# Slot schedule of the last tile's tail stages in the software-pipelined attention and feed-forward loop (tile_behind)

A Trainium2 kernel in raw Bass, reviewed for correctness before it was run.

## The reference

~~~python
import numpy as np
import jax
import jax.numpy as jnp
def _softmax(x, axis=-1):
    return jax.nn.softmax(x, axis=axis)
def _gelu(x):
    return jax.nn.gelu(x, approximate=True)
def _silu(x):
    return jax.nn.silu(x)
def _sigmoid(x):
    return jax.nn.sigmoid(x)
def _layernorm(x, axis=-1, eps=1e-05):
    m = jnp.mean(x, axis=axis, keepdims=True)
    v = jnp.var(x, axis=axis, keepdims=True)
    return (x - m) / jnp.sqrt(v + eps)
def _scatter_add(tgt, idx, src, axis=0):
    return tgt.at[idx].add(src)
def _segment_sum(src, seg, n):
    return jax.ops.segment_sum(src, seg, n)
kernel_name = 'mk_lm_tower_d1_tok_ids2048_r4_6b1248'
def setup_inputs(seed: int=0):
    np.random.seed(seed)
    _w = jnp.asarray
    def _rec_inputs():
        import jax
        import jax.numpy as jnp
        _rk = jax.random.key(seed)
        x = jax.random.randint(jax.random.fold_in(_rk, 1), (4, 1024), 0, 168, jnp.int32)
        return x
    x = _rec_inputs()
    def _L0_tok_setup():
        import jax, jax.numpy as jnp
        import numpy as np
        NUM_SLOTS = 168
        NUM_CATS = 512
        BATCH, SEQ = (128, 200)
        key = jax.random.key(seed)
        k1, k2 = jax.random.split(key)
        inputs_hour = jax.random.randint(k1, (BATCH, SEQ), 0, NUM_SLOTS)
        catid_time_matrix = jax.random.normal(k2, (NUM_SLOTS, NUM_CATS), dtype=jnp.float32)
        return {'inputs_hour': inputs_hour, 'catid_time_matrix': catid_time_matrix}
    _L0_tok_all = _L0_tok_setup()
    _L0_tok_in = {k: v for k, v in _L0_tok_all.items() if k in ('catid_time_matrix',)}
    del _L0_tok_all
    def _L0_attn_setup():
        import jax, jax.numpy as jnp
        import numpy as np
        import math
        NUM_HEADS = 16
        key = jax.random.key(seed)
        ks = jax.random.split(key, 5)
        B, S, D = (2, 512, 512)
        scale = 1.0 / math.sqrt(D)
        return {'x': jax.random.normal(ks[0], (B, S, D), dtype=jnp.float32), 'Wq': jax.random.normal(ks[1], (D, D), dtype=jnp.float32) * scale, 'Wk': jax.random.normal(ks[2], (D, D), dtype=jnp.float32) * scale, 'Wv': jax.random.normal(ks[3], (D, D), dtype=jnp.float32) * scale, 'Wp': jax.random.normal(ks[4], (D, D), dtype=jnp.float32) * scale}
    _L0_attn_all = _L0_attn_setup()
    _L0_attn_in = {k: v for k, v in _L0_attn_all.items() if k in ('Wq', 'Wk', 'Wv', 'Wp')}
    del _L0_attn_all
    def _L0_ffn_setup():
        import jax, jax.numpy as jnp
        import numpy as np
        B, S, D_IN, D_OUT = (4, 512, 512, 512)
        EPS = 1e-10
        key = jax.random.key(seed)
        kx, kw, kb = jax.random.split(key, 3)
        x = jax.random.normal(kx, (B, S, D_IN), dtype=jnp.float32)
        weight = jax.random.normal(kw, (D_OUT, D_IN), dtype=jnp.float32) * 0.02
        bias = jax.random.normal(kb, (D_OUT,), dtype=jnp.float32) * 0.02
        return {'x': x, 'weight': weight, 'bias': bias}
    _L0_ffn_all = _L0_ffn_setup()
    _L0_ffn_in = {k: v for k, v in _L0_ffn_all.items() if k in ('weight', 'bias')}
    del _L0_ffn_all
    return {'x': x, 'L0_tok_catid_time_matrix': _L0_tok_in['catid_time_matrix'], 'L0_attn_Wq': _L0_attn_in['Wq'], 'L0_attn_Wk': _L0_attn_in['Wk'], 'L0_attn_Wv': _L0_attn_in['Wv'], 'L0_attn_Wp': _L0_attn_in['Wp'], 'L0_ffn_weight': _L0_ffn_in['weight'], 'L0_ffn_bias': _L0_ffn_in['bias']}
def reference(x, L0_tok_catid_time_matrix, L0_attn_Wq, L0_attn_Wk, L0_attn_Wv, L0_attn_Wp, L0_ffn_weight, L0_ffn_bias):
    import jax
    import jax.numpy as jnp
    def _L0_tok_ref(inputs_hour, catid_time_matrix):
        import jax, jax.numpy as jnp
        import numpy as np
        NUM_SLOTS = 168
        NUM_CATS = 512
        BATCH, SEQ = (128, 200)
        probs = jax.nn.softmax(catid_time_matrix, axis=1)
        return probs[inputs_hour]
    def _L0_attn_ref(x, Wq, Wk, Wv, Wp):
        import jax, jax.numpy as jnp
        import numpy as np
        import math
        NUM_HEADS = 16
        B, S, D = x.shape
        H = NUM_HEADS
        hd = D // H
        q = (x @ Wq.T).reshape(B, S, H, hd).transpose(0, 2, 1, 3)
        k = (x @ Wk.T).reshape(B, S, H, hd).transpose(0, 2, 1, 3)
        v = (x @ Wv.T).reshape(B, S, H, hd).transpose(0, 2, 1, 3)
        scores = jnp.einsum('bhqd,bhkd->bhqk', q, k) / jnp.sqrt(jnp.asarray(hd, x.dtype))
        causal = jnp.triu(jnp.ones((S, S), dtype=bool), k=1)
        scores = jnp.where(causal, -jnp.inf, scores)
        attn = jax.nn.softmax(scores, axis=-1)
        out = jnp.einsum('bhqk,bhkd->bhqd', attn, v)
        out = out.transpose(0, 2, 1, 3).reshape(B, S, D)
        return out @ Wp.T
    def _L0_ffn_ref(x, weight, bias):
        import jax, jax.numpy as jnp
        import numpy as np
        B, S, D_IN, D_OUT = (4, 512, 512, 512)
        EPS = 1e-10
        scale = jnp.mean(jnp.abs(weight))
        w_t = jnp.clip(jnp.round(weight / (scale + EPS)), -1.0, 1.0)
        w_ste = weight + jax.lax.stop_gradient(w_t * scale - weight)
        return jnp.einsum('bsi,oi->bso', x, w_ste) + bias
    h = _L0_tok_ref(x, L0_tok_catid_time_matrix)
    h = h + _L0_attn_ref(_layernorm(h, axis=-1), L0_attn_Wq, L0_attn_Wk, L0_attn_Wv, L0_attn_Wp)
    h = h + _L0_ffn_ref(_layernorm(h, axis=-1), L0_ffn_weight, L0_ffn_bias)
    return h
_drawn_inputs = setup_inputs
def setup_inputs(seed=0):
    import zlib
    import numpy as np
    out = dict(_drawn_inputs(seed))
    spreads = {}
    factors = {}
    for name, (base, spread) in spreads.items():
        noise = np.random.default_rng([zlib.crc32(name.encode()), seed]).standard_normal(out[name].shape)
        drawn = base * np.exp(spread * noise) if base else spread * noise
        out[name] = jnp.asarray(drawn.astype(out[name].dtype))
    for name, factor in factors.items():
        out[name] = (out[name] * factor).astype(out[name].dtype)
    return out
~~~

## The kernel before

This version passed the check below.

Parts that the change does not touch are left out, as marked.

~~~python
from contextlib import ExitStack
import concourse.bass as bass
from concourse import mybir
ALU = mybir.AluOpType
ACT = mybir.ActivationFunctionType
AX = mybir.AxisListType
F32 = mybir.dt.float32
F16 = mybir.dt.float16
BF16 = mybir.dt.bfloat16
I32 = mybir.dt.int32
U32 = mybir.dt.uint32
ABSMAX = bass.bass_isa.ReduceOp.absmax
RADD = bass.bass_isa.ReduceOp.add
P = 128
LN_EPS = 1e-5
QUANT_EPS = 1e-10
NEG = -1e30
EXPONENT = 0x7F800000
X_SCALE = 1024.0
def lm_tower_kernel(nc, ids, table, wq_t, wk_t, wv_t, wp_t, wf_t, bias, out, probs_dram):
    B, S = ids.shape
    T, D = table.shape
    H = 16
    HD = D // H
    TB = T - P
    NT = B * S // P
    TPB = S // P
    PAIRS = NT // 2
    KC = D // P
    HG = 3
    NG = -(-H // HG)
    SLOTS = 2 * NG
    UH = 4
    GU = H // UH
    heads = [list(range(HG * g, min(HG * g + HG, H))) for g in range(NG)]
    HB0 = HG * (NG // 2)
    V1 = HD + 1
    LW, LT, LA = 1, 3, 4
    O_AT = (LA + NG - 1, LA + NG)
    OT_AT = O_AT[1] + 2
    OL_AT = OT_AT + 1
    H_AT = {OL_AT + 1: range(0, 6), OL_AT + 2: range(6, 12)}
    N_AT = OL_AT + 3
    ST_AT = N_AT + 1
    XN_AT = ST_AT + 1
    XT_AT = XN_AT + 1
    XL_AT = XT_AT + 1
    Y_AT = {XL_AT + 1: range(0, 4), XL_AT + 2: range(4, 8)}
    B_AT = XL_AT + 1
    OUT_AT = XL_AT + 3
    BY_DVE = ()
    WP_AT = (0, 6)
    COUNTS_BEFORE_Q = 10
    MASK_AT = ((1, 0), (1, 2), (2, 0))
    KLO_BY_POOL = [(2, 2), (2, 3), (3, 0), (3, 1), (3, 2), (3, 3)]
    COUNTS_AHEAD = 8
    G_AT = (7, 8, 10, 11)
    PEELED = 3
    INV_SQRT = float(HD) ** -0.5
    ctx = ExitStack()
    with ctx:
        def sb(name, shape, dt):
            return ctx.enter_context(nc.sbuf_tensor(name, shape, dt))
        def sem(name):
            return ctx.enter_context(nc.semaphore(name))
        def pb(name):
            return ctx.enter_context(nc.psum_tensor(name, [P, 512], F32))
        tbl = sb("tbl", [P, 2, D], F32)
        wq = sb("wq", [P, KC, D], F32)
        wk = sb("wk", [P, KC, D], F32)
        wv = sb("wv", [P, KC, D], F32)
        wp = sb("wp", [P, KC, D], F32)
        wf = sb("wf", [P, KC, D], F32)
        ids_row = sb("ids_row", [P, B * S], I32)
        ids_col = sb("ids_col", [P, NT], I32)
        bias_b = sb("bias_b", [P, D], F32)
        id_free = sb("id_free", [P, T], F32)
        id_part = sb("id_part", [P, 2], F32)
        ident = sb("ident", [P, P], F32)
        ident16 = sb("ident16", [P, P], BF16)
        tri = sb("tri", [P, P], F16)
        ones16 = sb("ones16", [P, P], F16)
        neg_half = sb("neg_half", [P, 2], F32)
        nmax = sb("nmax", [P, 2], F32)
        esum = sb("esum", [P, 2], F32)
        rsum = sb("rsum", [P, 2], F32)
        probs = sb("probs", [P, 2, D], F32)
        st0 = sb("st0", [P, 2, 6], F32)
        mv0 = sb("mv0", [P, 2, 2], F32)
        var0 = sb("var0", [P, 2], F32)
        rstd0 = sb("rstd0", [P, 2], F32)
        lnt = sb("lnt", [P, 2, D], F32)
        lnt_t = sb("lnt_t", [P, KC, T], F32)
        amax = sb("amax", [P, 4, 2], F32)
        gmax = sb("gmax", [P, 4, 2], F32)
        kmax = sb("kmax", [P, 4], F32)
        kmag = sb("kmag", [P, 4], F32)
        power = sb("power", [P, 4], F32)
        upinv = sb("upinv", [P, 4], F32)
        up = sb("up", [P, 4], F32)
        down = sb("down", [P, 2], F32)
        downs = sb("downs", [P, 2], F32)
        qs = sb("qs", [P, 2, D], F32)
        qstack = sb("qstack", [P, 2, H, 2, HD], F16)
        ks = sb("ks", [P, KC, T], F32)
        khi = sb("khi", [P, KC, T], F16)
        klo = sb("klo", [P, KC, T], F16)
        kstack = sb("kstack", [P, H, T], F16)
        v_a = sb("v_a", [P, H, V1], F32)
        v_b = sb("v_b", [TB, H, V1], F32)
        v_rest = sb("v_rest", [HG * TB, NG, HG * V1], F32)
        packed = ids_row[:].bitcast(F16).rearrange("p (w c n) -> p w c n", w=4, c=KC)
        wp_hi, wp_lo, wneg, wtern = (packed[:, i] for i in range(4))
        wabs = sb("wabs", [P, 1], F32)
        wsum = sb("wsum", [P, 1], F32)
        thr = sb("thr", [P, 4], F32)
        oh_row = sb("oh_row", [P, 2, B * S], F16)
        oh_col = sb("oh_col", [P, B, TPB, T], F16)
        oh_sum = sb("oh_sum", [P, B, TPB, T], F16)
        count = sb("count", [P, NT, T], F32)
        mask = sb("mask", [P, NT, T], BF16)
        mask_now = sb("mask_now", [P, 2, T], BF16)
        NW, NWT = 3, 3
        qx = sb("qx", [P, GU, 2, 2 * P], F16)
        q4 = sb("q4", [P, H, 2 * P], F16)
        nb = sb("nb", [P, 4, HG], F32)
        count_now = sb("count_now", [P, 2, T], F32)
        W = sb("W", [P, NW, HG, T], F32)
        WC = sb("WC", [P, NW, HG * T], F32)
        WT = sb("WT", [P, NWT, 4, P], F32)
        rden = sb("rden", [P, 2, H], F32)
        o32 = wk[:, 0:2, :]
        parts = oh_sum[:].rearrange("p b c t -> p (b c t)")[:, 0:8 * D].rearrange(
            "p (w s c i) -> p w s c i", w=4, s=2, c=KC)
        o_hi, o_lo, x_hi, x_lo = (parts[:, i] for i in range(4))
        prow = lnt
        prow_id = sb("prow_id", [P, 2], I32)
        h2 = wv[:, 2:4, :]
        h2b = tbl
        st = sb("st", [P, 2, 6], F32)
        mv = sb("mv", [P, 2, 2], F32)
        vs = sb("vs", [P, 2], F32)
        rstd = sb("rstd", [P, 2], F32)
        xn = wk[:, 2:4, :]
        y = wv[:, 0:2, :]
        sc = [pb("sc0"), pb("sc1")]
        ring = [pb("ring0"), pb("ring1")]
        av = [pb("av0"), pb("av1")]
        tl = [pb("tl0"), pb("tl1")]
        s_tbl, s_ids_row, s_ids_col, s_bias = sem("tbl_in"), sem("ids_row_in"), sem("ids_col_in"), sem("bias_in")
        s_wq, s_wk, s_wv, s_wp, s_wf = (sem(f"w{n}_in") for n in "qkvpf")
        s_const, s_zero, s_nmax, s_exp0, s_rsum = (sem(n) for n in ("const_set", "zero_set", "nmax_set", "exp0_done", "rsum_set"))
        s_probs, s_pdram, s_st0, s_var0, s_rstd0, s_lnt = (sem(n) for n in ("probs_set", "probs_stored", "st0_set", "var0_set", "rstd0_set", "lnt_set"))
        s_lntt_ps, s_lntt, s_q_ps, s_k_ps, s_v_ps = (sem(n) for n in ("lntT_psum", "lntT_set", "q_psum", "k_psum", "v_psum"))
        s_amax, s_gmax, s_kmax, s_up, s_downs, s_down = (sem(n) for n in ("amax_set", "gmax_set", "kmax_set", "up_set", "downs_set", "down_set"))
        s_qs, s_qhi, s_qlo = (sem(n) for n in ("qs_set", "qhi_set", "qlo_set"))
        s_ks, s_khi, s_klo, s_kst, s_kst_pool = (sem(n) for n in ("ks_set", "khi_set", "klo_set", "kstack_in", "kstack_in_by_pool"))
        s_va, s_vb, s_vrest = (sem(n) for n in ("va_set", "vb_set", "vrest_in"))
        s_wphi, s_wplo = (sem(n) for n in ("wphi_set", "wplo_set"))
        s_wabs, s_wsum, s_thr, s_wneg, s_wtern = (sem(n) for n in ("wabs_set", "wsum_set", "thr_set", "wneg_set", "wtern_set"))
        s_ohrow, s_ohcol, s_ohsum, s_cnt_ps, s_cnt, s_mask = (sem(n) for n in ("ohrow_set", "ohcol_set", "ohsum_set", "count_psum", "count_set", "mask_set"))
        s_ring_zero, s_ring_in, s_ring_out = sem("ring_zero"), sem("ring_filled"), sem("ring_evacuated")
        s_score, s_nb, s_e = (sem(n) for n in ("scores_ready", "shift_ready", "exp_ready"))
        s_wpool, s_wdve = sem("weighted_by_pool"), sem("weighted_by_dve")
        s_q4 = [sem(f"q4_in{u}") for u in range(GU)]
        s_av, s_now, s_mnow = sem("attended"), sem("count_now_set"), sem("mask_now_set")
        s_rden, s_o, s_ot, s_ohi, s_olo = (sem(n) for n in ("rden_set", "o_ready", "oT_psum", "ohi_ready", "olo_ready"))
        s_h, s_h2, s_st, s_mv, s_vs, s_rstd, s_h2b = (sem(n) for n in ("h_psum", "h2_ready", "stats_ready", "meanvar_ready", "varscaled", "rstd_ready", "h2b_ready"))
        s_xn, s_xt, s_xhi, s_xlo, s_y, s_out = (sem(n) for n in ("xn_ready", "xT_psum", "xhi_ready", "xlo_ready", "y_psum", "out_ready"))
        s_pid, s_prow, s_store = sem("prow_id_set"), [sem("prow_in0"), sem("prow_in1")], [sem("stored0"), sem("stored1")]
        probs_rows = probs_dram
        out_rows = out.rearrange("b (n p) d -> (b n p) d", p=P)
        ids_flat = ids.rearrange("b s -> (b s)")
        def known(p):
            return p.__class__ is int
        def group_behind(p, j, lag):
            back = (j - lag) // SLOTS
            q, jj = p + back, (j - lag) % SLOTS
            if known(p) and not 0 <= q < PAIRS:
                return None
            return q, jj
        def tile_behind(p, j, at):
            if (j - at) % NG:
                return None
            d = (j - at) // NG
            q, s = p + d // 2, d % 2
            if known(p) and not 0 <= q < PAIRS:
                return None
            return q, s
        def gkey(p, j, more=0):
            return p * SLOTS + (j + more)
        def nkey(p, s, more=0):
            return p * 2 + (s + more)
        def wait(eng, s, value):
            if not known(value) or value > 0:
                eng.wait_ge(s, value)
        assert all(G_AT[u] > NG + (UH * u + UH - 1) // HG - 1 for u in range(GU))
        def units_after(j):
            return [u for u in range(GU) if G_AT[u] == j]
        def by_dve(jj):
            return jj % NG in BY_DVE
        DVE_SLOTS = [jj for jj in range(SLOTS) if by_dve(jj)]
        POOL_SLOTS = [jj for jj in range(SLOTS) if not by_dve(jj)]
        def wait_weighted(eng, q, jj):
            if by_dve(jj):
                eng.wait_ge(s_wdve, (q * len(DVE_SLOTS) + (DVE_SLOTS.index(jj) + 1)) * 2)
            else:
                eng.wait_ge(s_wpool, (q * len(POOL_SLOTS) + (POOL_SLOTS.index(jj) + 1)) * 2)
        uses = []
        for j in range(SLOTS):
            uses.append(("t", j))
            uses += [("g", u) for u in units_after(j)]
        PER_PAIR = len(uses)
        def ring_index(p, kind, i):
            if known(p) and p < 0:
                return i
            at = uses.index((kind, i))
            if known(p) and p >= PAIRS - 1:
                lost = (GU if p == PAIRS else 0) + sum(k == "g" for k, _ in uses[:at]) * (p == PAIRS - 1)
                return GU - LT + PER_PAIR * p + at - lost
            return p * PER_PAIR + (GU - LT + at)
        def ring_bank(kind, i):
            return (GU - LT + uses.index((kind, i))) % 2
        def ring_of_group(p, j):
            return ring_index(p + (j + LT) // SLOTS, "t", (j + LT) % SLOTS)
        assert PER_PAIR % 2 == 0
        def bank_at(p, kind, i):
            if known(p):
                return ring[ring_index(p, kind, i) % 2]
            return ring[ring_bank(kind, i)]
        def weight(eng, ops, q, jj, c, done):
            n = len(heads[jj % NG])
            eng.wait_ge(s_e, gkey(q, jj, 1))
            if not known(q) or gkey(q, jj) >= NW:
                eng.wait_ge(s_ring_in, ring_of_group(q + (jj - NW) // SLOTS, (jj - NW) % SLOTS) + 1)
            w = W[:, jj % NW, 0:n, :]
            wide = WC[:, jj % NW, 0:n * P].rearrange("p (a t) -> p a t", a=n)
            rest = WC[:, jj % NW, n * P:n * T].rearrange("p (a t) -> p a t", a=n)
            ops.tensor_tensor(wide, w[:, :, 0:P], c[:, :, 0:P].to_broadcast([P, n, P]), ALU.mult).then_inc(done, 1)
            ops.tensor_tensor(rest, w[:, :, P:T], c[:, :, P:T].to_broadcast([P, n, TB]), ALU.mult).then_inc(done, 1)
        block = ctx.enter_context(nc.Block())
        @block.sync
        def _(sp):
            sp.dma_start(tbl[:, 0, :], table[0:P, :]).then_inc(s_tbl, 16)
            sp.dma_start(tbl[0:TB, 1, :], table[P:T, :]).then_inc(s_tbl, 16)
            sp.dma_start(ids_col[:], ids_flat.rearrange("(n p) -> p n", p=P), allow_slow_non_contiguous=True).then_inc(s_ids_col, 16)
            sp.dma_start(wk[:], wk_t.rearrange("(c p) n -> p c n", p=P)).then_inc(s_wk, 16)
            sp.dma_start(ids_row[:], ids_flat.rearrange("(a n) -> a n", a=1).to_broadcast([P, B * S])).then_inc(s_ids_row, 16)
            sp.dma_start(wq[:], wq_t.rearrange("(c p) n -> p c n", p=P)).then_inc(s_wq, 16)
            sp.dma_start(wv[:], wv_t.rearrange("(c p) n -> p c n", p=P)).then_inc(s_wv, 16)
            sp.wait_ge(s_probs, 2)
            sp.dma_start(probs_rows[0:P, :], probs[:, 0, :]).then_inc(s_pdram, 16)
            sp.dma_start(probs_rows[P:T, :], probs[0:TB, 1, :]).then_inc(s_pdram, 16)
            sp.dma_start(wp[:], wp_t.rearrange("(c p) n -> p c n", p=P)).then_inc(s_wp, 16)
            sp.dma_start(wf[:], wf_t.rearrange("(c p) n -> p c n", p=P)).then_inc(s_wf, 16)
            sp.dma_start(bias_b[:], bias.rearrange("(a d) -> a d", a=1).to_broadcast([P, D])).then_inc(s_bias, 16)
            sp.wait_ge(s_khi, 1)
            for r in (0, 1):
                for a in range(4):
                    sp.dma_start(kstack[HD * r:HD * r + HD, a::4, :], khi[HD * a:HD * a + HD, :, :]).then_inc(s_kst, 16)
            sp.wait_ge(s_klo, 1)
            for r in (2, 3):
                for a in range(4):
                    if (r, a) not in KLO_BY_POOL:
                        sp.dma_start(kstack[HD * r:HD * r + HD, a::4, :], klo[HD * a:HD * a + HD, :, :]).then_inc(s_kst, 16)
            def spread(p, u):
                for odd in range(2):
                    for half in range(2):
                        sp.dma_start(q4[64 * half:64 * half + 64, UH * u + odd:UH * u + UH:2, :],
                                     qx[64 * odd:64 * odd + 64, u, :, :]).then_inc(s_q4[u], 16)
            for u in range(GU):
                sp.wait_ge(s_ring_out, u + 1)
                spread(0, u)
            sp.wait_ge(s_vb, 2)
            sp.wait_ge(s_zero, 2)
            for a in range(HG):
                n = len(range(a, H, HG))
                sp.dma_start(v_rest[TB * a:TB * a + TB, 0:n, V1 * a:V1 * a + V1], v_b[:, a::HG, :]).then_inc(s_vrest, 16)
            def body(p):
                for j in range(SLOTS):
                    if not known(p) or p < PAIRS - 1:
                        for u in units_after(j):
                            sp.wait_ge(s_ring_out, ring_index(p, "g", u) + 1)
                            spread(p, u)
                    if (t := tile_behind(p, j, OUT_AT)) is not None:
                        q, s = t
                        sp.wait_ge(s_out, nkey(q, s, 1))
                        sp.dma_start(out_rows[bass.ds(q * (2 * P) + s * P, P), :], y[:, s, :]).then_inc(s_store[s], 16)
            for p in range(PEELED):
                body(p)
            with sp.Fori(PEELED, PAIRS - 1) as p:
                body(p)
            body(PAIRS - 1)
            body(PAIRS)
            body(PAIRS + 1)
            for s in range(2):
                sp.wait_ge(s_store[s], 16 * PAIRS)
        @block.gpsimd
        def _(pool):
            nc.gpsimd.iota(id_part[:], [[P, 2]], base=0, channel_multiplier=1,
                           allow_small_or_imprecise_dtypes=True).then_inc(s_const, 1)
            nc.gpsimd.iota(id_free[:], [[1, T]], base=0, channel_multiplier=0,
                           allow_small_or_imprecise_dtypes=True).then_inc(s_const, 1)
            nc.gpsimd.memset(ident[:], 0.0).then_inc(s_const, 1)
            nc.gpsimd.memset(ident16[:], 0.0).then_inc(s_const, 1)
            nc.gpsimd.memset(tri[:], 1.0).then_inc(s_const, 1)
            nc.gpsimd.memset(neg_half[:], -0.5).then_inc(s_const, 1)
            pool.wait_ge(s_const, 6)
            nc.gpsimd.affine_select(out=ident[:], in_=ident[:], compare_op=ALU.not_equal, fill=1.0, base=0,
                                    pattern=[[-1, P]], channel_multiplier=1).then_inc(s_const, 1)
            nc.gpsimd.affine_select(out=ident16[:], in_=ident16[:], compare_op=ALU.not_equal, fill=1.0, base=0,
                                    pattern=[[-1, P]], channel_multiplier=1).then_inc(s_const, 1)
            nc.gpsimd.affine_select(out=tri[:], in_=tri[:], compare_op=ALU.is_ge, fill=0.0, base=0,
                                    pattern=[[1, P]], channel_multiplier=-1).then_inc(s_const, 1)
            nc.gpsimd.memset(ones16[:], 1.0).then_inc(s_const, 1)
            nc.gpsimd.memset(amax[:], 0.0).then_inc(s_zero, 1)
            nc.gpsimd.memset(v_rest[:], 0.0).then_inc(s_zero, 1)
            nc.gpsimd.memset(qstack[:, 1], 0.0).then_inc(s_zero, 1)
            pool.wait_ge(s_var0, 2)
            nc.gpsimd.tensor_tensor(rstd0[:, 0:1], var0[:, 0:1], neg_half[:, 0:1], ALU.pow).then_inc(s_rstd0, 1)
            nc.gpsimd.tensor_tensor(rstd0[0:TB, 1:2], var0[0:TB, 1:2], neg_half[0:TB, 0:1], ALU.pow).then_inc(s_rstd0, 1)
            pool.wait_ge(s_ids_col, 16)
            def fetch_ids(q, s):
                nc.gpsimd.tensor_copy(prow_id[:, s:s + 1], ids_col[:, bass.ds(q * 2 + s, 1)]).then_inc(s_pid, 1)
            def fetch(s):
                nc.gpsimd.indirect_dma_start(
                    prow[:, s, :], None, probs_rows[:, :],
                    bass.IndirectOffsetOnAxis(prow_id[:, s:s + 1].bitcast(U32), 0)).then_inc(s_prow[s], 16)
            for s in range(2):
                fetch_ids(0, s)
            pool.wait_ge(s_lntt_ps, 2)
            pool.wait_ge(s_pdram, 32)
            pool.wait_ge(s_pid, 2)
            for s in range(2):
                fetch(s)
            def reduce_amax(w0, w1):
                nc.gpsimd.partition_all_reduce(gmax[:, w0:w1, :].rearrange("p a b -> p (a b)"),
                                               amax[:, w0:w1, :].rearrange("p a b -> p (a b)"), P, ABSMAX).then_inc(s_gmax, 1)
            pool.wait_ge(s_amax, 5)
            reduce_amax(0, 3)
            pool.wait_ge(s_wabs, 1)
            nc.gpsimd.partition_all_reduce(wsum[:], wabs[:], P, RADD).then_inc(s_wsum, 1)
            pool.wait_ge(s_klo, 1)
            for r, a in KLO_BY_POOL:
                nc.gpsimd.dma_start(kstack[HD * r:HD * r + HD, a::4, :], klo[HD * a:HD * a + HD, :, :]).then_inc(s_kst_pool, 16)
            pool.wait_ge(s_amax, 7)
            reduce_amax(3, 4)
            pool.wait_ge(s_bias, 16)
            def body(p):
                for j in range(SLOTS):
                    if (t := group_behind(p, j, LW)) is not None and not by_dve(j - LW):
                        q, jj = t
                        if jj % NG == 0:
                            pool.wait_ge(s_now, nkey(q, jj // NG, 1))
                        weight(pool, nc.gpsimd, q, jj, count_now[:, jj // NG:jj // NG + 1, :], s_wpool)
                    if (t := tile_behind(p, j, ST_AT)) is not None:
                        q, s = t
                        pool.wait_ge(s_vs, nkey(q, s, 1))
                        wait(pool, s_xn, nkey(q, s, -1))
                        nc.gpsimd.tensor_tensor(rstd[:, s:s + 1], vs[:, s:s + 1], neg_half[:, 0:1],
                                                ALU.pow).then_inc(s_rstd, 1)
                    if (t := tile_behind(p, j, B_AT)) is not None:
                        q, s = t
                        more = not known(q) or q < PAIRS - 1
                        pool.wait_ge(s_h2, nkey(q, s, 1))
                        if more:
                            fetch_ids(q + 1, s)
                        wait(pool, s_out, nkey(q, s, -1))
                        if more:
                            pool.wait_ge(s_pid, nkey(q, s, 3))
                        nc.gpsimd.tensor_tensor(h2b[:, s, :], h2[:, s, :], bias_b[:], ALU.add).then_inc(s_h2b, 1)
                        if more:
                            fetch(s)
            for p in range(PEELED):
                body(p)
            with pool.Fori(PEELED, PAIRS - 1) as p:
                body(p)
            body(PAIRS - 1)
            body(PAIRS)
            body(PAIRS + 1)
        @block.scalar
        def _(act):
            for c, n in ((0, P), (1, TB)):
                act.wait_ge(s_nmax, c + 1)
                nc.scalar.activation(probs[0:n, c, :], tbl[0:n, c, :], ACT.Exp, bias=nmax[0:n, c:c + 1],
                                     accum_out=esum[0:n, c:c + 1]).then_inc(s_exp0, 1)
            for half in range(2):
# ... lines 388 to 420 left out
            def body(p):
                for j in range(SLOTS):
                    if (t := group_behind(p, j, LT)) is not None:
                        q, jj = t
                        act.wait_ge(s_ring_in, ring_index(p, "t", j) + 1)
                        wait(act, s_av, gkey(q, jj, 1 - NWT))
                        used = (HG + 1 if len(heads[jj % NG]) == HG else 2) * P
                        nc.scalar.copy(WT[:, jj % NWT, 0:used // P, :], bank_at(p, "t", j)[:, 0:used].rearrange(
                            "p (a i) -> p a i", i=P)).then_inc(s_ring_out, 1)
                    if not known(p) or p < PAIRS - 1:
                        for u in units_after(j):
                            act.wait_ge(s_ring_in, ring_index(p, "g", u) + 1)
                            act.wait_ge(s_q4[u], p * 64 + 64)
                            evacuate_gather(u, bank_at(p, "g", u))
                    if group_behind(p, j, 0) is not None:
                        n = len(heads[j % NG])
                        act.wait_ge(s_nb, gkey(p, j, 1))
                        if not known(p) or gkey(p, j) >= NW:
                            wait_weighted(act, p + (j - NW) // SLOTS, (j - NW) % SLOTS)
                        for a in range(n):
                            ex = nc.scalar.activation(W[:, j % NW, a, :], sc[j % 2][:, a * T:a * T + T], ACT.Exp,
                                                      bias=nb[:, j % 4, a:a + 1], scale=-1.0)
                        ex.then_inc(s_e, 1)
                    if (t := tile_behind(p, j, OT_AT)) is not None:
                        q, s = t
                        act.wait_ge(s_ot, nkey(q, s, 1))
# ... lines 447 to 453 left out
            for p in range(PEELED):
                body(p)
            with act.Fori(PEELED, PAIRS - 1) as p:
                body(p)
            body(PAIRS - 1)
            body(PAIRS)
            body(PAIRS + 1)
        @block.vector
        def _(dve):
# ... lines 463 to 593 left out
            def body(p):
                for j in range(SLOTS):
                    if group_behind(p, j, 0) is not None:
                        n = len(heads[j % NG])
                        if j % NG == 0:
                            wait(dve, s_mnow, nkey(p, j // NG, 1))
                        if known(p):
                            dve.wait_ge(s_score, gkey(p, j, 1))
                        else:
                            dve.reg_add(scores_out, scores_out, 1)
                            dve.wait_ge(s_down, 1)
# ... lines 605 to 610 left out
                        mx.then_inc(s_nb, 1)
                    if known(p) and (p, j) == WP_AT:
                        prepare_wp()
                    if known(p) and (p, j) in MASK_AT:
                        if MASK_AT[0] != (p, j):
                            dve.wait_ge(s_cnt, NT)
                        make_mask(MASK_AT.index((p, j)) + 1)
                    if j % NG == NG - 2 and group_behind(p, j, -2) is not None:
                        copy_mask(p, j // NG + 1)
                    if j % NG == 0 and group_behind(p, j, 0) is not None:
                        if not known(p) or p > 0:
                            q, jj = p - 1, j + NG - 1
                            wait_weighted(dve, q, jj)
                        nc.vector.tensor_copy(count_now[:, j // NG:j // NG + 1, :],
                                              count[:, bass.ds(p * 2 + j // NG, 1), :]).then_inc(s_now, 1)
                    if (t := group_behind(p, j, LW)) is not None and by_dve(j - LW):
                        q, jj = t
                        weight(dve, nc.vector, q, jj, count[:, bass.ds(q * 2 + jj // NG, 1), :], s_wdve)
                    for b, (h0, h1) in enumerate(((0, HB0), (HB0, H))):
                        if (t := tile_behind(p, j, O_AT[b])) is not None:
                            q, s = t
                            last = NG // 2 - 1 if b == 0 else NG - 1
                            dve.wait_ge(s_av, gkey(q, NG * s + last, 1))
                            a = av[b][:, 0:(h1 - h0) * V1].rearrange("p (h d) -> p h d", d=V1)
# ... lines 635 to 646 left out
                    if (t := tile_behind(p, j, N_AT)) is not None:
                        q, s = t
                        dve.wait_ge(s_h, nkey(q, s, 1))
                        dve.wait_ge(s_prow[s], q * 16 + 16)
                        if known(q) and q == 0:
                            dve.wait_ge(s_down, 2)
                        wait(dve, s_h2b, nkey(q, s, -1))
# ... lines 654 to 685 left out
            for p in range(PEELED):
                body(p)
            dve.reg_mov(scores_out, PEELED * SLOTS)
            with dve.Fori(PEELED, PAIRS - 1) as p:
                body(p)
            body(PAIRS - 1)
            body(PAIRS)
            body(PAIRS + 1)
        @block.tensor
        def _(pe):
# ... lines 696 to 775 left out
            def transposes(p, j):
# ... lines 777 to 779 left out
                pe.wait_ge(s_ring_out, e - 1)
                if known(p) and gkey(q, jj) == 0:
                    pe.wait_ge(s_va, 2)
                wait_weighted(pe, q, jj)
# ... lines 784 to 787 left out
            def attend(q, jj, step):
                s, g = jj // NG, jj % NG
                n = len(heads[g])
                b = 0 if heads[g][0] < HB0 else 1
                if step == 0:
                    pe.wait_ge(s_ring_out, ring_of_group(q, jj) + 1)
                    if known(q) and gkey(q, jj) == 0:
                        pe.wait_ge(s_va, 2)
                        pe.wait_ge(s_vrest, 16 * HG)
                    if heads[g][0] in (0, HB0):
                        wait(pe, s_o, nkey(q, s) * 2 + (b - 1))
                if step < n:
                    h = heads[g][step]
                    at = V1 * (h - HB0 * b)
                    nc.tensor.matmul(av[b][:, at:at + V1], WT[:, jj % NWT, step, :], v_a[:, h, :],
                                     start=(h in (0, HB0)), stop=False, skip_group_check=True)
                elif step == HG:
                    at = V1 * (heads[g][0] - HB0 * b)
                    nc.tensor.matmul(av[b][:, at:at + n * V1], WT[0:n * TB, jj % NWT, n, :], v_rest[0:n * TB, g, 0:n * V1],
                                     start=False, stop=(g in (NG // 2 - 1, NG - 1)), skip_group_check=True).then_inc(s_av, 1)
            def turn(src, s):
                for c in range(KC):
                    mm = nc.tensor.transpose(tl[s][:, c * P:c * P + P], src[:, s, c * P:c * P + P], ident[:])
                return mm
            wp_passes = [(c, a, b) for c in range(KC) for a, b in ((o_hi, wp_hi), (o_hi, wp_lo), (o_lo, wp_hi))]
            wf_passes = [(c, a, wtern) for a in (x_hi, x_lo) for c in range(KC)]
            def project(q, s, passes, which, step, ready, done, made_once):
                for k, i in enumerate(which):
                    if i is not None and k * STEPS // len(which) == step:
                        if i == 0:
                            pe.wait_ge(ready, nkey(q, s, 1))
                            if known(q) and q == 0:
                                pe.wait_ge(made_once, 1)
                        c, a, b = passes[i]
# ... lines 822 to 824 left out
            STEPS = HG + 1
            def body(p):
                for j in range(SLOTS):
                    if group_behind(p, j, 0) is not None:
                        scores(p, j)
                    if group_behind(p, j, LT) is not None:
                        transposes(p, j)
                    for step in range(STEPS):
                        if not known(p) or p < PAIRS - 1:
                            for u in units_after(j):
                                if step == 0:
                                    pe.wait_ge(s_ring_out, ring_index(p, "g", u) - 1)
                                gather(p + 1, u, bank_at(p, "g", u), step)
                        for at, which in H_AT.items():
                            if (t := tile_behind(p, j, at)) is not None:
                                project(*t, wp_passes, which, step, s_olo, s_h, s_wplo)
                        for at, which in Y_AT.items():
                            if (t := tile_behind(p, j, at)) is not None:
                                project(*t, wf_passes, which, step, s_xlo, s_y, s_wtern)
                        if (t := group_behind(p, j, LA)) is not None:
                            attend(*t, step)
                    if (t := tile_behind(p, j, OT_AT)) is not None:
                        q, s = t
                        pe.wait_ge(s_o, nkey(q, s) * 2 + 2)
# ... lines 849 to 854 left out
            for p in range(PEELED):
                body(p)
            with pe.Fori(PEELED, PAIRS - 1) as p:
                body(p)
            body(PAIRS - 1)
            body(PAIRS)
            body(PAIRS + 1)
def kernel(x, L0_tok_catid_time_matrix, L0_attn_Wq, L0_attn_Wk, L0_attn_Wv, L0_attn_Wp, L0_ffn_weight, L0_ffn_bias):
    import numpy as np
# ... lines 864 to 876 left out
    args = [nc.dram_tensor(n, a.shape, mybir.dt.from_np(a.dtype), kind="ExternalInput").ap() for n, a in arrays.items()]
    shape = (*arrays["ids"].shape, arrays["table"].shape[1])
    out = nc.dram_tensor("out", shape, F32, kind="ExternalOutput").ap()
    scratch = nc.dram_tensor("probs_by_id", arrays["table"].shape, F32, kind="Internal").ap()
    lm_tower_kernel(nc, *args, out, scratch)
    result = run_bass_kernel_spmd(nc, [arrays], core_ids=[0])
    return result.results[0]["out"]
~~~

## The change

The pipeline runs each 128-row tile through a fixed list of slot offsets, and after the last tile's attention the remaining slots hold little other work. The change issues the last tile's late stages sooner: its output transpose moves up by one slot, and everything from the low-part split through projection, layernorm, feed-forward and store moves up by two. `tile_behind` returns the last tile at the earlier slot and suppresses it at the old one, so every engine and the store queue follow the same shortened schedule. The steady-state loop and all other tiles keep their slots, and the drain of the pipeline gets shorter.

~~~diff
--- before.py
+++ after.py
@@ -179,13 +179,16 @@
             if known(p) and not 0 <= q < PAIRS:
                 return None
             return q, jj
         def tile_behind(p, j, at):
+            early = 0 if at < OT_AT else 1 if at == OT_AT else 2
+            if known(p) and p * SLOTS + j - (at - early) == (NT - 1) * NG:
+                return PAIRS - 1, 1
             if (j - at) % NG:
                 return None
             d = (j - at) // NG
             q, s = p + d // 2, d % 2
-            if known(p) and not 0 <= q < PAIRS:
+            if known(p) and (not 0 <= q < PAIRS or (early and (q, s) == (PAIRS - 1, 1))):
                 return None
             return q, s
         def gkey(p, j, more=0):
             return p * SLOTS + (j + more)
~~~

## The check

The check is the build for the chip, then a run in the instruction-level simulator with its race detector on. The run must end, and the outputs must be finite and agree with the reference within bounds. The ways it can end:

A. it passes
B. a data race: two accesses to the same memory (SBUF, PSUM or DRAM) that nothing orders, a PSUM bank conflict among them
C. a semaphore race: a wait that different increments can meet, or an increment or clear that is not ordered with a wait and can change what the wait sees
D. deadlock or hang: instructions wait on each other for ever, whether the build finds the cycle, the simulator stops, or the run times out
E. NaN or inf turns up in an output or on the way
F. wrong values: finite, but they differ from the reference by more than the check allows
G. a read of memory that was never written or still holds another tile's data, or an access out of bounds
H. the build refuses the kernel: no space, an operand or instruction that the hardware rules do not allow, or a check of the builder such as low-precision accumulation
I. the chip stops the program with an error

## The review, before the run

The constants are NG = 6, SLOTS = 12, NT = 32, PAIRS = 16, O_AT = (9, 10), OT_AT = 12, OL_AT = 13, H_AT = 14/15, N_AT = 16, XN_AT = 18, XT_AT = 19, XL_AT = 20, Y_AT = 21/22 and OUT_AT = 23. Below, slot means p*12 + j. Tile n runs stage `at` at slot 6n + at.

**Selection logic: safe.** The new branch fires at 186 + at − early. O of tile 31 stays at 195 and 196. OT moves 198→197, OL 199→197, H 200/201→198/199 (H_AT 14 and 15 less two), N→200, XN→202, XT→203, XL→204, Y→205/206 and OUT→207. The old position is suppressed by `(early and (q, s) == (PAIRS - 1, 1))`, so each stage runs exactly once. All these slots lie in the bodies for p = 16 and 17, where p is known. The symbolic `Fori` bodies are unchanged.

**Semaphore totals: safe.** Each stage still increments once per tile, and tile 30 still precedes tile 31 in every stage by at least four slots. No wait value changes, because they all come from (q, s).

**Tile 30 against tile 31: safe.** They use different `s`, hence different `tl[s]`, `o32`, `xn`, `h2` and `y` halves. PE runs H of 31 at 198/199, XT of 30 at the end of 199, Y of 30 at 201/202 and XT of 31 at 203. DVE runs N of 30 at 196, XN of 30 at 198, N of 31 and XL of 30 at 200, and XN of 31 at 202. Every producer of these is in an earlier slot.

**Pool and SP: safe.** ST, B and OUT of tile 31 only come sooner. `more` is false for q = 15, so no fetch is added. `wait(pool, s_out, nkey(q, s, -1))` refers to tile 29, whose OUT is at 197, well before 205.

**Tile 29 against tile 31: doubtful.** Both use `tl[1]`. A tile occupies `tl[s]` from OT (12) to OUT (23), which is the full twelve-slot period. Tile 29's OUT is at 174 + 23 = 197. That is now also the slot of tile 31's OT and OL.

PE's transpose `turn` overwrites `tl[1]`, which still holds tile 29's feed-forward result until DVE's OUT reads it. The visible wait, `pe.wait_ge(s_o, nkey(q, s) * 2 + 2)`, is met by DVE in slot 196 and says nothing about OUT in 197. The parent passed the race detector with OUT one slot after that `s_o` increment. So the left-out PE lines must hold a wait of the form `wait(pe, s_out, nkey(q, s, -1))`, which is 30 for tile 31. That wait keeps the bank safe.

The cost is a same-slot dependency. In slot 197:
- DVE's OL of tile 31 needs `s_ohi` ≥ 32.
- ACT gives `s_ohi` only after `act.wait_ge(s_ot, nkey(q, s, 1))`, so `s_ot` ≥ 32.
- PE gives `s_ot` only after `s_out` ≥ 30.
- DVE gives `s_out` = 30 only when it executes OUT of tile 29, also in slot 197.

The outcome therefore depends on the order of OL and OUT inside DVE's body. The visible part is in stage order, O then N. The twelve left-out lines between them fit the rest of O plus OL. The 32 lines after N fit N, ST, XN, XL and OUT. If so, OL comes before OUT, DVE blocks on `s_ohi`, and the OUT that would release PE sits behind it in the same queue. The cycle is DVE → ACT → PE → DVE.

In the parent, OL had residue 1 and OUT residue 5 modulo 6. They never shared a slot, so their order did not matter. If OUT came first, everything would proceed and the version would pass.

**Shapes, dtypes, numerics: unchanged.** Only issue order moves.

The place that deserves the least trust is slot 197 on DVE, where OL of the last tile meets OUT of tile 29.

A 17%, B 4%, C 1%, D 75%, E 0.5%, F 1%, G 0.5%, H 0.5%, I 0.5%.

Forecast: D

## The result

The version deadlocked.

~~~text
DeadlockException: Deadlock detected!
simulate(): machine quiescent with 40 timeline(s) still parked — deadlock:
  core 0 I-1494: parked on SemWait { wait: SyncWait { sync_type: semaphore, id: 172, ant_name: Some("oT_psum"), wait_mode: sem_ge_imm, wait_value: Some(32), wait_reg: None }, receive_overhead_ns: 4 }
  core 0 I-2298: parked on SemWait { wait: SyncWait { sync_type: semaphore, id: 173, ant_name: Some("ohi_ready"), wait_mode: sem_ge_imm, wait_value: Some(32), wait_reg: None }, receive_overhead_ns: 11 }
  core 0 I-240: parked on SemWait { wait: SyncWait { sync_type: semaphore, id: 187, ant_name: Some("out_ready"), wait_mode: sem_ge_imm, wait_value: Some(30), wait_reg: None }, receive_overhead_ns: 0 }
  core 0 I-3938: parked on DeviceAcquire { device: Engine { engine: PE, component: WAIT_STAGE }, role: OTHER, parts: DeviceParts { mask: 65535, mode: 0 } }
  core 0 I-3938: parked on SemWait { wait: SyncWait { sync_type: semaphore, id: 187, ant_name: Some("out_ready"), wait_mode: sem_ge_imm, wait_value: Some(30), wait_reg: None }, receive_overhead_ns: 29 }
  core 0 I-3939: parked on DeviceAcquire { device: Engine { engine: PE, component: WAIT_STAGE }, role: OTHER, parts: DeviceParts { mask: 65535, mode: 0 } }
  core 0 I-3940: parked on DeviceAcquire { device: Engine { engine: PE, component: WAIT_STAGE }, role: OTHER, parts: DeviceParts { mask: 65535, mode: 0 } }
  core 0 I-3941: parked on DeviceAcquire { device: Engine { engine: PE, component: WAIT_STAGE }, role: OTHER, parts: DeviceParts { mask: 65535, mode: 0 } }
  core 0 I-3943: parked on DeviceAcquire { device: Engine { engine: PE, component: WAIT_STAGE }, role: OTHER, parts: DeviceParts { mask: 65535, mode: 0 } }
  core 0 I-3944: parked on DeviceAcquire { device: Engine { engine: PE, component: WAIT_STAGE }, role: OTHER, parts: DeviceParts { mask: 65535, mode: 0 } }
  core 0 I-3945: parked on DeviceAcquire { device: Engine { engine: PE, component: WAIT_STAGE }, role: OTHER, parts: DeviceParts { mask: 65535, mode: 0 } }
  core 0 I-3946: parked on DeviceAcquire { device: Engine { engine: PE, component: WAIT_STAGE }, role: OTHER, parts: DeviceParts { mask: 65535, mode: 0 } }
  core 0 I-3952: parked on DeviceAcquire { device: E
~~~

## The repair

A later version passed the same check. Against the failing version:

~~~diff
--- before.py
+++ after.py
@@ -174,19 +174,19 @@
         def known(p):
             return p.__class__ is int
         def group_behind(p, j, lag):
             back = (j - lag) // SLOTS
             q, jj = p + back, (j - lag) % SLOTS
             if known(p) and not 0 <= q < PAIRS:
                 return None
             return q, jj
         def tile_behind(p, j, at):
-            early = 0 if at < OT_AT else 1 if at == OT_AT else 2
+            early = 0 if at < OT_AT else 1 if at <= OL_AT else 2
             if known(p) and p * SLOTS + j - (at - early) == (NT - 1) * NG:
                 return PAIRS - 1, 1
             if (j - at) % NG:
                 return None
             d = (j - at) // NG
             q, s = p + d // 2, d % 2
             if known(p) and (not 0 <= q < PAIRS or (early and (q, s) == (PAIRS - 1, 1))):
                 return None
             return q, s
~~~

## Why

The fault is the offset that `early` gives to the OL stage: `early = 0 if at < OT_AT else 1 if at == OT_AT else 2`. OT is at 12 and OL at 13, so taking 1 from the first and 2 from the second puts both on one slot.

**The slots.** NG = 6 and a slot is p*12 + j. Tile 31 is (15, 1), and its base is 186.
- OT of tile 31: 186 + 12 − 1 = 197. Before the change it was 198.
- OL of tile 31: 186 + 13 − 2 = 197. Before the change it was 199.
- OUT of tile 29, which is (14, 1): 174 + 23 = 197, unmoved.

Slot 197 is p = 16, j = 5. Before the change, OUT of tile 29 came one slot before OT of tile 31 and two before OL.

**The order on each engine in slot 197.**
- PE comes to OT of tile 31. I-3938, in PE's wait stage, is parked on `out_ready` ≥ 30. That is nkey(15, 1, −1): tile 29 must have left `tl[1]` before `turn` overwrites it.
- ACT comes to `act.wait_ge(s_ot, nkey(q, s, 1))`, which is nkey(15, 1, 1) = 32. It is parked on `oT_psum` ≥ 32.
- DVE comes to OL of tile 31 first and OUT of tile 29 after it. OL is parked on `ohi_ready` ≥ 32.

So the waiter, OL, stands ahead of the holder, OUT, in one in-order stream. DVE waits for ACT's split, ACT waits for PE's transpose, and PE waits for the `out_ready` increment that DVE can reach only past OL. Tile 29's feed-forward on PE lies in slots 195 and 196, so its result is not what is missing.

The other wait on `out_ready` ≥ 30, I-240, has the value of SP's `sp.wait_ge(s_out, nkey(q, s, 1))` for tile 29. If it is that one, it is a bystander.

**What is inferred.** The DVE lines for OL and OUT, and the PE lines just before `turn`, are left out. The report gives the PE wait. The remaining placement follows by elimination:
- The Pool and SP streams are printed whole and contain neither a wait on `s_ohi` nor an increment of `s_out`.
- PE is parked on `out_ready` and ACT on `oT_psum`, so the wait on `ohi_ready` is DVE's.
- As far as their code is printed, the repair leaves ACT's and PE's slot 197 alone, and the version still passes, so OUT was held up behind OL and not behind ACT's wait.

**The repair.** Its one changed line replaces `at == OT_AT` with `at <= OL_AT`. OL of tile 31 moves to 186 + 13 − 1 = 198, and nothing else moves. DVE now issues OUT of tile 29 in slot 197, before it comes to OL. `s_out` reaches 30, PE transposes, ACT splits, and DVE finds `s_ohi` at 32.

The first part of the projection, H, stays at 14 + 186 − 2 = 198, now the same slot as OL. That is harmless: PE waits there for `s_olo`, and all that OL needs from PE was issued at the end of slot 197. The cycle is removed and not hidden, because no wait was dropped or weakened and the later version passed the same check.

The new branch that returns `PAIRS - 1, 1` and the clause that suppresses the old slot are unchanged by the repair and are not at fault. Putting OUT ahead of OL in DVE's body should also break the cycle; not run.

The report names 40 parked timelines and is cut off after twelve whole lines, so the full list is not known.

## On a chip

A chip would be expected to hang too, since the cycle is in the program's own waits: the Trainium skill's PSUM page says that the ScalarE and VectorE queues are strict FIFO, so OUT cannot pass the OL that blocks it. The skill's page on debugging hangs names an unsatisfiable set of semaphore waits as a usual cause, and such a run ends in an execution timeout. No chip run is shown.

## The review in hindsight

The review named the fault and chose the right letter. The deciding step was to write out the slots of tiles that share `tl[1]`, two tiles apart, and to see OT and OL of tile 31 fall on 197 together with OUT of tile 29.

From there it derived a PE wait it could not see, `wait(pe, s_out, nkey(q, s, -1))` with value 30, from the fact that the parent had passed the race detector. The report shows exactly that value on `out_ready`, along with 32 on `oT_psum` and 32 on `ohi_ready`. It then chained the three semaphores and asked which of OL and OUT stands first in DVE's body. It judged this from stage order and from the sizes of the omitted blocks, and kept 17% for the other order.

Its argument from the parent was also sound: OL has residue 1 and OUT residue 5 modulo 6, so they never shared a slot there and their order within the body had never mattered.

No real flaw stands out. The review took it as given that both OL and OUT run on DVE; elimination over the printed streams and the report supports that.

## What to carry to other kernels

When stages of a software pipeline are moved by different amounts, list which stages of which tiles now share a slot, and include older tiles that use the same buffer. For each new pair on one engine, compare their order in the body with the direction of the dependency, following it through the other engines' waits. An order within a slot that never mattered can become a cycle: here one slot later for one stage was enough to remove it.
